# A change to a kernel

A Trainium2 kernel in raw Bass. Each change is traced through the code before it is run; then its result is given, and at the end why.

## The inputs

The reference program's inputs, by name, type and shape:

~~~text
x: float32 [64, 32, 512]
itok_B_0_15: int32 [64]
itok_B_0_31: int32 [64]
itok_Bx16_0_63: int32 [64, 16]
itok_B_207_1644: int32 [64]
L0_cond_weights: float32 [16, 32, 32]
L1_cond_weight: float32 [16, 512, 512]
L2_cond_weights: float32 [32, 32, 32]
L2_cond_biases: float32 [32, 1, 32]
L3_cond_Wq: float32 [4096, 512]
L3_cond_Wk: float32 [1024, 512]
L3_cond_Wv: float32 [1024, 512]
L3_cond_Wo: float32 [512, 4096]
L3_cond_q_norm_w: float32 [128]
L3_cond_k_norm_w: float32 [128]
L3_cond_k_cache: float32 [64, 32, 8, 128]
L3_cond_v_cache: float32 [64, 32, 8, 128]
~~~

## The kernel

This version passes the check below. Parts that the changes do not touch are left out, as marked.

~~~python
from contextlib import ExitStack
import numpy as np
import concourse.bass as bass
import concourse.mybir as mybir
ALU = mybir.AluOpType
ACT = mybir.ActivationFunctionType
F32 = mybir.dt.float32
F32R = mybir.dt.float32r
I32 = mybir.dt.int32
P = 128
B, S, HID = 64, 32, 512
ROWS = B * S
GB = P // S
G = B // GB
IC = HID // P
CONDS, SUBJ = 16, 32
D, HQ, HK = 128, 32, 8
REP = HQ // HK
PAGES, PSIZE, NPP = 64, 32, 16
L = NPP * PSIZE
KEYS = L + S
PPT = P // PSIZE
KVD = HK * D
RC = ROWS // 512
CB = B // RC
THETA, EPS = 10000.0, 1e-6
SCALE = 1.0 / float(np.sqrt(D))
MASKED = -1e30
PI = float(np.float32(3.1415925))
TWO_PI = (6.28125, float(np.float32(0.0019353071795864769 // 2**-21 * 2**-21)))
TWO_PI += (2 * np.pi - TWO_PI[0] - TWO_PI[1],)
ROUND = 1.5 * 2**23
def rope_frequencies():
    exponent = np.arange(0, D, 2, dtype=np.float32) / np.float32(D)
    f = (1.0 / THETA ** exponent.astype(np.float64)).astype(np.float32)
    return np.concatenate([f, f]).reshape(P, 1)
class Alloc:
    def __init__(self, nc, ctx, stage):
        self.nc, self.ctx, self.stage = nc, ctx, stage
    def sb(self, name, shape, dt=F32):
        return self.ctx.enter_context(self.nc.sbuf_tensor(f"{self.stage}_{name}", shape, dt))
    def ps(self, name, cols=512):
        return self.ctx.enter_context(self.nc.psum_tensor(f"{self.stage}_{name}", [P, cols], F32))
    def sem(self, name, n=None):
        if n is None:
            return self.ctx.enter_context(self.nc.semaphore(f"{self.stage}_{name}"))
        return [self.ctx.enter_context(self.nc.semaphore(f"{self.stage}_{name}{i}")) for i in range(n)]
def f32(ap):
    return ap.bitcast(F32)
def stage_maps_values(nc, x, weight1, cond, subj, w0, w2, bias2, wv, wq, wk, table, seqlens, freq, qw, kw, ident,
                      early, x3t_hi, x3t_lo, rope, w_nat, stat, v_index, x3_dram, vn_dram):
    QUADS = G // 4
    PAIRS = G // 2
    UNITS = IC * QUADS
    QB = 4 * GB
    QR = 4 * P
    CH = 4
    CA = CONDS // CH
# ... lines 59 to 67 stand in the diff
        subj_sb = a_.sb("subj_ids", [1, B], I32)
        bias_all = a_.sb("bias_all", [P, SUBJ])
        eye = a_.sb("eye", [P, S])
        quadrant = a_.sb("quadrant", [P, GB])
        diag2 = a_.sb("diag2", [P, G, P])
        bias = a_.sb("bias", [P, G])
        freq_sb = a_.sb("freq", [P, 1])
        wcol = a_.sb("wcol", [P, 4])
        seq_i = a_.sb("seq_i", [P, B], I32)
        seq_f = a_.sb("seq_f", [P, B])
        step_i = a_.sb("step_i", [P, S], I32)
        step_f = a_.sb("step_f", [P, S])
        row_i = a_.sb("row_i", [P, 1], I32)
        row_f = a_.sb("row_f", [P, 1])
        with nc.sbuf_tensor("maps_even", [P, CONDS, IC, P], F32) as even:
            pass
        wvt_hi = a_.sb("wvt_hi", [P, IC, KVD], F32R)
        with nc.sbuf_tensor("maps_wv_nat", [P, IC * KVD], F32) as wv_nat:
            pass
        wvt_lo = a_.sb("wvt_lo", [P, IC, KVD], F32R)
        odd = a_.sb("odd", [P, CONDS * IC * P])
        slots = [a_.sb(f"slots{n}", [P, GB, IC, P]) for n in range(SLOTS)]
        banks = [a_.ps(f"bank{n}") for n in range(8)]
        spare = w_nat.rearrange("p m e -> p (m e)")
        w0_all = spare[:, 0:512].rearrange("p (n d) -> p n d", d=S)
        w2_all = spare[:, 512:1536].rearrange("p (n d) -> p n d", d=S)
        x2 = [spare[:, 1536 + 512 * v:2048 + 512 * v].rearrange("p (g o) -> p g o", g=4) for v in range(2)]
        x3 = [spare[:, 0:512].rearrange("p (g o) -> p g o", g=4),
              stat.rearrange("p b h -> p (b h)")[:, 0:512].rearrange("p (g o) -> p g o", g=4)]
        xin = [early[:, (p + 1) * 2 * HID:(p + 2) * 2 * HID].rearrange("p (g t) -> p g t", g=2) for p in range(1, PAIRS + 1)]
        diag0 = early[:, 0:G * P].rearrange("p (g r) -> p g r", g=G)
        x1t = rope
        adapters = [even, odd.rearrange("p (a c o) -> p a c o", a=CONDS, c=IC)]
        v_out = [odd[:, u * KVD:(u + 1) * KVD].rearrange("p (q h d) -> p q h d", q=GB, d=D) for u in range(U)]
        pages = odd[:, U * KVD:U * KVD + B * NPP].bitcast(I32).rearrange("p (b n) -> p b n", b=B)
        l1_ps, l2_ps, turn_ps = banks[2:4], banks[4:6], banks[6:8]
        v_ps = banks[0:4]
        turns, angle, cosine, sine = (rope[:, n, :] for n in range(4))
        ids_loaded = a_.sem("ids_loaded")
        ids_ready = a_.sem("ids_ready")
        w0_loaded = a_.sem("w0_loaded")
        w2_loaded = a_.sem("w2_loaded")
        x_loaded = a_.sem("x_loaded", PAIRS)
        adapters_loaded = [a_.sem(f"adapters_loaded{v}", CH) for v in range(2)]
        wv_loaded = a_.sem("wv_loaded")
        small_loaded = a_.sem("small_loaded")
        pages_loaded = a_.sem("pages_loaded")
        w_nat_loaded = a_.sem("w_nat_loaded")
        ident_steps = a_.sem("ident_steps")
        diag_zero = a_.sem("diag_zero")
        eye_ready = a_.sem("eye_ready")
        w0_ready = a_.sem("w0_ready")
        w2_ready = a_.sem("w2_ready")
        diag0_by_dve = a_.sem("diag0_by_dve")
        diag0_by_act = a_.sem("diag0_by_act")
        diag2_ready = a_.sem("diag2_ready")
        bias_ready = a_.sem("bias_ready")
        ones_added = a_.sem("ones_added")
        x1_done = a_.sem("x1_done", 2)
        x1_kept = a_.sem("x1_kept", 2)
        slots_by_dve = a_.sem("slots_by_dve")
        slots_by_act = a_.sem("slots_by_act")
        slots_by_pool = a_.sem("slots_by_pool")
        l1_groups = a_.sem("l1_groups")
        x2_kept = a_.sem("x2_kept")
        l2_done = a_.sem("l2_done")
        x3_kept = a_.sem("x3_kept")
        x3_turned = a_.sem("x3_turned")
        x3_stored = a_.sem("x3_stored", 2)
        x3t_hi_ready = a_.sem("x3t_hi_ready")
        x3t_lo_ready = a_.sem("x3t_lo_ready")
        wv_hi_ready = a_.sem("wv_hi_ready")
        wv_ready = a_.sem("wv_ready")
        v_done = a_.sem("v_done", U)
        v_ready = a_.sem("v_ready", U)
        v_stored = a_.sem("v_stored", U)
        iotas = a_.sem("iotas")
        chain = a_.sem("chain")
        reduced = a_.sem("reduced")
        sines = a_.sem("sines")
        block = ctx.enter_context(nc.Block())
        def numbers(ids, etype, first, count, most):
            _, values = nc.values_load_multi_w_load_instructions(
                ids[0:1, first:first + count], engines=(etype,), min_val=0, max_val=most - 1,
# ... lines 152 to 158 stand in the diff
            if n % (4 * QUADS) < 2:
                engine.wait_ge(ones_added, (n // (4 * QUADS) + 1) * CH)
            if n >= SLOTS:
                engine.wait_ge(l1_groups, n - SLOTS + 1)
        def fill(copy, done, table, ids, n):
            for b in share(table, n):
                copy(slots[n % SLOTS][:, b].rearrange("p c o -> p (c o)"),
                     adapters[n // (4 * QUADS) % 2][:, bass.ds(ids[n % 4 * GB + b], 1)].rearrange("p a c o -> p (a c o)")).then_inc(done, 1)
        def rows_of(Q):
            return slice(Q * QR, (Q + 1) * QR)
        @block.sync
        def _(sp):
            def load_adapters(q):
                if q >= 2:
# ... lines 173 to 179 stand in the diff
            sp.dma_start(cond_sb[:], cond.rearrange("(o b) -> o b", o=1)).then_inc(ids_loaded, 16)
            sp.dma_start(subj_sb[:], subj.rearrange("(o b) -> o b", o=1)).then_inc(ids_loaded, 16)
            sp.dma_start(w0_all.rearrange("p n d -> p (n d)"), w0).then_inc(w0_loaded, 16)
            sp.dma_start(w2_all.rearrange("p n d -> p (n d)"), w2).then_inc(w2_loaded, 16)
            sp.dma_start(bias_all[:], bias2).then_inc(w2_loaded, 16)
            for p in range(PAIRS):
                sp.dma_start(xin[p], x.rearrange("b s t -> (b s) t")[p * 2 * P:(p + 1) * 2 * P].rearrange("(g p) t -> p g t", p=P)
                             ).then_inc(x_loaded[p], 16)
            load_adapters(0)
            load_adapters(1)
            sp.dma_start(seq_i[:], seqlens.rearrange("(o b) -> o b", o=1).to_broadcast([P, B])).then_inc(small_loaded, 16)
            sp.dma_start(freq_sb[:], freq).then_inc(small_loaded, 16)
            sp.dma_start(wcol[:, 0:1], qw.rearrange("(p o) -> p o", o=1)).then_inc(small_loaded, 16)
            sp.dma_start(wcol[:, 1:2], kw.rearrange("(p o) -> p o", o=1)).then_inc(small_loaded, 16)
            for half in (slice(0, 64), slice(64, P)):
                partner = slice(64 - half.start, P - half.start)
                sp.dma_start(wcol[half, 2:3], qw.rearrange("(p o) -> p o", o=1)[partner]).then_inc(small_loaded, 16)
                sp.dma_start(wcol[half, 3:4], kw.rearrange("(p o) -> p o", o=1)[partner]).then_inc(small_loaded, 16)
            for k in range(UNITS):
                q, Q = divmod(k, QUADS)
                sp.wait_ge(x3_kept, k + 1)
                sp.dma_start(x3_dram[rows_of(Q)].rearrange("(g p) t -> p g t", p=P)[:, :, q * P:(q + 1) * P], x3[k % 2]).then_inc(x3_stored[k % 2], 16)
                if k == 1:
                    load_adapters(2)
                if k == 5:
                    load_adapters(3)
                if k == 9:
# ... lines 207 to 213 stand in the diff
            sp.wait_ge(slots_by_act, copied(BY_ACT, done))
            sp.wait_ge(slots_by_pool, copied(BY_POOL, done))
            sp.dma_start(pages, table.rearrange("(o b) n -> o b n", o=1).to_broadcast([P, B, NPP])).then_inc(pages_loaded, 16)
            for v in range(2):
                sp.wait_ge(x3_stored[v], 16 * (UNITS // 2))
            sp.wait_ge(x3_turned, UNITS)
            load_head_weights(sp, wq, wk, w_nat, 0, w_nat_loaded)
            for g in range(G):
                u = g % U
                sp.wait_ge(v_ready[u], (g // U + 1) * 2)
                for b in range(GB):
                    sp.dma_start(vn_dram[g * GB + b].rearrange("q s h d -> s q (h d)"),
                                 v_out[u][b * S:(b + 1) * S].rearrange("s q h d -> s q (h d)")).then_inc(v_stored[u], 16)
            for u in range(U):
                sp.wait_ge(v_stored[u], 16 * GB * (G // U))
            sp.wait_ge(w_nat_loaded, 32)
# ... lines 230 to 240 stand in the diff
            def add_ones(q, j):
                pool.wait_ge(adapters_loaded[q % 2][j], 16 * (q // 2) + 16)
# ... lines 243 to 252 stand in the diff
            nc.gpsimd.memset(ident[:], 0.0).then_inc(ident_steps, 1)
            pool.wait_ge(ident_steps, 1)
            nc.gpsimd.affine_select(out=ident[:], in_=ident[:], compare_op=ALU.not_equal, fill=1.0,
                                    base=0, pattern=[[-1, P]], channel_multiplier=1).then_inc(ident_steps, 1)
            nc.gpsimd.memset(diag0, 0.0).then_inc(diag_zero, 1)
            nc.gpsimd.iota(step_i[:], pattern=[[1, S]], base=0, channel_multiplier=0).then_inc(iotas, 1)
            pool.wait_ge(iotas, 1)
            for c in range(PPT):
                nc.gpsimd.iota(row_i[c * PSIZE:(c + 1) * PSIZE], pattern=[[1, 1]], base=0,
                               channel_multiplier=1).then_inc(iotas, 1)
            pool.wait_ge(iotas, 1 + PPT)
# ... lines 264 to 277 stand in the diff
            copy = nc.vector.tensor_copy
            def maps0(Q):
                ids = numbers(cond_sb, mybir.EngineType.DVE, Q * QB, QB, CONDS)
                for g in range(4):
                    for b in range(GB):
                        rows = slice(b * S, (b + 1) * S)
# ... lines 284 to 295 stand in the diff
                copy(x1t[:, 0:2, p * 2 * P:(p + 1) * 2 * P], banks[p % 4 * 2].rearrange("p (c r) -> p c r", c=2)).then_inc(x1_kept[0], 1)
            def add_bias(k):
                Q = k % QUADS
                dve.wait_ge(l2_done, k + 1)
                if k >= 2:
# ... lines 301 to 307 stand in the diff
                q, Q = divmod(k, QUADS)
                dve.wait_ge(x3t_hi_ready, k + 1)
# ... lines 310 to 316 stand in the diff
            def fill_part(n):
                if n % 4 == 0:
                    Q = n // 4 % QUADS
                    ids[:] = numbers(cond_sb, mybir.EngineType.DVE, Q * QB, QB, CONDS)
                may_fill(dve, n)
                fill(copy, slots_by_dve, BY_DVE, ids, n)
            ids = [None] * QB
            dve.wait_ge(ids_loaded, 32)
            nc.vector.tensor_scalar(cond_sb[:], cond_sb[:], 0, CONDS - 1, ALU.max, ALU.min).then_inc(ids_ready, 1)
            nc.vector.tensor_scalar(subj_sb[:], subj_sb[:], 0, SUBJ - 1, ALU.max, ALU.min).then_inc(ids_ready, 1)
            dve.wait_ge(ident_steps, 2)
            for b in range(GB):
                rows = slice(b * S, (b + 1) * S)
                last = copy(eye[rows, :], ident[rows, b * S:(b + 1) * S])
            last.then_inc(eye_ready, 1)
            dve.wait_ge(eye_ready, 1)
            dve.wait_ge(w0_loaded, 16)
            nc.vector.tensor_tensor(w0_all, w0_all, eye[:].unsqueeze(1).to_broadcast([P, CONDS, S]), ALU.add).then_inc(w0_ready, 1)
            dve.wait_ge(diag_zero, 1)
            dve.wait_ge(w0_ready, 1)
            dve.wait_ge(ids_ready, 2)
            maps0(0)
            nc.vector.tensor_reduce(quadrant[:], ident.rearrange("p (b c) -> p b c", b=GB), mybir.AxisListType.X, ALU.add).then_inc(w2_ready, 1)
            dve.wait_ge(w2_loaded, 32)
            nc.vector.tensor_tensor(w2_all, w2_all, eye[:].unsqueeze(1).to_broadcast([P, SUBJ, S]), ALU.add).then_inc(w2_ready, 1)
            maps0(2)
# ... lines 343 to 365 stand in the diff
            dve.wait_ge(iotas, 1 + PPT)
            dve.wait_ge(l1_groups, 4 * UNITS)
            steps = [0]
            def then(instruction):
                steps[0] += 1
                instruction.then_inc(chain, 1)
                dve.wait_ge(chain, steps[0])
            nc_v = nc.vector
            then(nc_v.tensor_copy(seq_f[:], seq_i[:]))
            then(nc_v.tensor_copy(step_f[:], step_i[:]))
            then(nc_v.tensor_copy(row_f[:], row_i[:]))
            then(nc_v.tensor_scalar(wcol[0:64, 2:4], wcol[0:64, 2:4], -1.0, None, ALU.mult))
            shape = [P, B, S]
            then(nc_v.tensor_tensor(angle.rearrange("p (b s) -> p b s", b=B), seq_f.rearrange("p (b o) -> p b o", o=1).to_broadcast(shape),
                                    step_f.rearrange("p (o s) -> p o s", o=1).to_broadcast(shape), ALU.add))
            then(nc_v.tensor_scalar(angle, angle, freq_sb[:, 0:1], None, ALU.mult))
            then(nc_v.tensor_scalar(turns, angle, float(1 / (2 * np.pi)), ROUND, ALU.mult, ALU.add))
            then(nc_v.tensor_scalar(turns, turns, ROUND, None, ALU.subtract))
            for part in TWO_PI:
                then(nc_v.scalar_tensor_tensor(angle, turns, -part, angle, ALU.mult, ALU.add))
            then(nc_v.tensor_scalar(turns, angle, float(np.pi / 2), float(-2 * np.pi), ALU.is_gt, ALU.mult))
            then(nc_v.scalar_tensor_tensor(turns, angle, float(np.pi / 2), turns, ALU.add, ALU.add))
            for t in (angle, turns):
                steps[0] += 1
                nc_v.tensor_scalar(t, t, PI, -PI, ALU.min, ALU.max).then_inc(chain, 1)
                dve.wait_ge(chain, steps[0])
                dve.sem_inc(reduced, 1)
            dve.wait_ge(pages_loaded, 16)
            for c in range(PPT):
                rows = slice(c * PSIZE, (c + 1) * PSIZE)
                then(nc_v.tensor_scalar(v_index[rows, :, :], pages[rows, :, :].rearrange("p b (t c) -> p b t c", c=PPT)[:, :, :, c],
                                        float(PSIZE), row_f[rows, 0:1], ALU.mult, ALU.add))
            dve.wait_ge(x3_turned, UNITS)
            dve.wait_ge(x3_stored[1], 16 * (UNITS // 2))
            then(nc_v.tensor_copy(stat[:, :, HK], seq_f[:]))
            dve.wait_ge(sines, 2)
            for n, (src, w) in enumerate(((cosine, 0), (sine, 2), (cosine, 1), (sine, 3))):
                then(nc_v.tensor_scalar(rope[:, n, :], src, wcol[:, w:w + 1], None, ALU.mult))
        @block.scalar
        def _(act):
            def copy(out, in_):
                return nc.scalar.activation(out, in_, ACT.Copy)
            def maps0(Q):
                ids = numbers(cond_sb, mybir.EngineType.Activation, Q * QB, QB, CONDS)
                for g in range(4):
                    for b in range(GB):
                        rows = slice(b * S, (b + 1) * S)
                        last = copy(diag0[rows, Q * 4 + g, b * S:(b + 1) * S],
                                    w0_all[rows, bass.ds(ids[g * GB + b], 1), :].rearrange("p n d -> p (n d)"))
                    last.then_inc(diag0_by_act, 1)
            def keep_x1(p):
                act.wait_ge(x1_done[1], p + 1)
                copy(x1t[:, 2:4, p * 2 * P:(p + 1) * 2 * P], banks[p % 4 * 2 + 1].rearrange("p (c r) -> p c r", c=2)).then_inc(x1_kept[1], 1)
            def keep_x2(k):
                act.wait_ge(l1_groups, 4 * k + 4)
                if k >= 2:
                    act.wait_ge(l2_done, k - 1)
                copy(x2[k % 2].rearrange("p g o -> p (g o)"), l1_ps[k % 2][:]).then_inc(x2_kept, 1)
            def split_high(k):
                q, Q = divmod(k, QUADS)
# ... lines 426 to 432 stand in the diff
                     wv_nat[:, part]).then_inc(wv_hi_ready, 1)
            def fill_part(n):
                if n % 4 == 0:
                    Q = n // 4 % QUADS
                    ids[:] = numbers(cond_sb, mybir.EngineType.Activation, Q * QB, QB, CONDS)
                may_fill(act, n)
                fill(copy, slots_by_act, BY_ACT, ids, n)
            def keep_values(g):
                u = g % U
                act.wait_ge(v_done[u], g // U + 1)
                if g >= U:
                    act.wait_ge(v_stored[u], g // U * (16 * GB))
                for n in range(2):
                    copy(v_out[u][:, :, n, :], v_ps[2 * u + n].rearrange("p (q d) -> p q d", q=GB)).then_inc(v_ready[u], 1)
            ids = [None] * QB
            act.wait_ge(w0_ready, 1)
            act.wait_ge(diag_zero, 1)
            act.wait_ge(ids_ready, 2)
            maps0(1)
            maps0(3)
            for p in range(PAIRS):
                keep_x1(p)
            for n in range(SLOTS):
                fill_part(n)
            for k in range(UNITS):
                for n in range(4 * k + SLOTS, min(4 * (k + 1) + SLOTS, 4 * UNITS)):
                    fill_part(n)
                keep_x2(k)
# ... lines 461 to 468 stand in the diff
            split_high(UNITS - 1)
            for g in range(2, 10):
                keep_values(g)
            act.wait_ge(reduced, 2)
            nc.scalar.activation(sine, angle, ACT.Sin).then_inc(sines, 1)
            nc.scalar.activation(cosine, turns, ACT.Sin).then_inc(sines, 1)
            for g in range(10, G):
                keep_values(g)
        @block.tensor
        def _(pe):
            def layer0(p):
                pe.wait_ge(x_loaded[p], 16)
                Q, half = divmod(p, 2)
                pe.wait_ge(diag0_by_act if Q % 2 else diag0_by_dve, Q // 2 * 4 + half * 2 + 2)
                for n in range(2):
                    if p >= 4:
                        pe.wait_ge(x1_kept[n], p - 3)
                    bank = banks[p % 4 * 2 + n]
                    for c in range(2 * n, 2 * n + 2):
                        for g in range(2):
                            at = (c % 2) * 2 * P + g * P
                            last = nc.tensor.matmul(bank[:, at:at + P], xin[p][:, g, c * P:(c + 1) * P], diag0[:, 2 * p + g, :],
                                                    start=True, stop=True)
                    last.then_inc(x1_done[n], 1)
            def layer1(k):
                Q = k % QUADS
                if k == 0:
                    for n in range(2):
                        pe.wait_ge(x1_kept[n], PAIRS)
                if k >= 2:
                    pe.wait_ge(x2_kept, k - 1)
                for g in range(4):
                    n = 4 * k + g
                    pe.wait_ge(slots_by_dve, copied(BY_DVE, n + 1))
                    pe.wait_ge(slots_by_act, copied(BY_ACT, n + 1))
                    if share(BY_POOL, n):
                        pe.wait_ge(slots_by_pool, copied(BY_POOL, n + 1))
                    for c in range(IC):
                        for b in range(GB):
                            at = (Q * 4 + g) * P + b * S
                            last = nc.tensor.matmul(l1_ps[k % 2][b * S:(b + 1) * S, g * P:(g + 1) * P], x1t[:, c, at:at + S],
                                                    slots[n % SLOTS][:, b, c, :], start=(c == 0), stop=(c == IC - 1))
                    last.then_inc(l1_groups, 1)
            def layer2(k):
                Q = k % QUADS
                pe.wait_ge(x2_kept, k + 1)
                if k < QUADS:
                    pe.wait_ge(diag2_ready, 4 * Q + 4)
                if k >= 2:
                    pe.wait_ge(x3_kept, k - 1)
                for g in range(4):
                    last = nc.tensor.matmul(l2_ps[k % 2][:, g * P:(g + 1) * P], diag2[:, 4 * Q + g, :], x2[k % 2][:, g, :],
                                            start=True, stop=True)
                last.then_inc(l2_done, 1)
            def turn(k):
                pe.wait_ge(x3_kept, k + 1)
                if k >= 2:
                    pe.wait_ge(x3t_lo_ready, k - 1)
                for g in range(4):
                    last = nc.tensor.transpose(turn_ps[k % 2][:, g * P:(g + 1) * P], x3[k % 2][:, g, :], ident[:])
# ... lines 529 to 542 stand in the diff
                                                    start=(c == 0 and k == 0), stop=(c == IC - 1 and k == 2))
                last.then_inc(v_done[u], 1)
            for p in range(PAIRS):
                layer0(p)
            for k in range(UNITS):
                layer1(k)
                if k >= 1:
                    layer2(k - 1)
                if k >= 2:
                    turn(k - 2)
            values(0)
            layer2(UNITS - 1)
            turn(UNITS - 2)
            values(1)
            turn(UNITS - 1)
            for g in range(2, G):
                values(g)
def load_head_weights(sp, wq, wk, w_nat, h, loaded):
    sp.dma_start(w_nat[:, 0, :], wk[bass.ds(h, 1)].rearrange("h p c e -> p (h c e)")).then_inc(loaded, 16)
    sp.dma_start(w_nat[:, 1:, :], wq[bass.ds(h, 1)].rearrange("h p m c e -> p (h m) (c e)")).then_inc(loaded, 16)
def stage_projection(nc, wq, wk, ident, x3t_hi, x3t_lo, rope, w_nat, stat, qt_dram, kn_dram):
    with ExitStack() as ctx:
        a_ = Alloc(nc, ctx, "proj")
        M = 1 + REP
        TPH = RC * M
        RING = 5
        w_hi = [a_.sb(f"w_hi{u}", [P, M, IC, P], F32R) for u in range(2)]
        w_lo = [a_.sb(f"w_lo{u}", [P, M, IC, P], F32R) for u in range(2)]
        ones = a_.sb("ones", [P, P])
        raw = [a_.sb(f"raw{n}", [P, 512]) for n in range(2)]
        q_squares = [[a_.sb(f"q_squares{v}{r}", [P, 512]) for r in range(REP)] for v in range(2)]
        k_squares = a_.sb("k_squares", [P, 512])
        by_cos = [a_.sb(f"by_cos{n}", [P, 512]) for n in range(2)]
        by_sin = [a_.sb(f"by_sin{n}", [P, 512]) for n in range(2)]
        q_out = [a_.sb(f"q_out{n}", [P, CB, REP, S]) for n in range(2)]
        k_out = [a_.sb(f"k_out{n}", [P, CB, S]) for n in range(2)]
        k_rms = a_.sb("k_rms", [P, 512])
        stat_t = a_.sb("stat_t", [P, CB, S])
        proj_ps = [a_.ps(f"proj{k}") for k in range(RING)]
        ksum_ps = a_.ps("ksum")
        qsum_ps = a_.ps("qsum")
        w_loaded = a_.sem("w_loaded")
        w_hi_ready = a_.sem("w_hi_ready")
        w_ready = a_.sem("w_ready")
        ones_ready = a_.sem("ones_ready")
        proj_done = a_.sem("proj_done")
        raw_ready = a_.sem("raw_ready")
        swapped = a_.sem("swapped")
        squared = a_.sem("squared")
        ksum_done = a_.sem("ksum_done")
        qsum_done = a_.sem("qsum_done")
        k_mean = a_.sem("k_mean")
        k_root = a_.sem("k_root")
        k_scaled = a_.sem("k_scaled")
        inverted = a_.sem("inverted")
        stat_turned = a_.sem("stat_turned")
        stat_ready = a_.sem("stat_ready")
        products = a_.sem("products")
        rotated = a_.sem("rotated")
        q_stored = a_.sem("q_stored", 2)
        k_stored = a_.sem("k_stored", 2)
        block = ctx.enter_context(nc.Block())
        def heads(engine, head):
            for u in range(2):
                head(u, u, u == 0, False)
            with engine.Fori(1, HK // 2 - 1) as i:
                for u in range(2):
                    head(i * 2 + u, u, False, False)
            for u in range(2):
                head(HK - 2 + u, u, False, u == 1)
        @block.sync
        def _(sp):
            def head(h, u, first, last):
                if not last:
                    sp.wait_ge(w_ready, M)
                    sp.wait_ge(w_ready, h * M + M)
                    load_head_weights(sp, wq, wk, w_nat, h + 1, w_loaded)
                for rc in range(RC):
                    sp.wait_ge(rotated, h * TPH + (rc + 1) * M)
                    sp.dma_start(qt_dram[bass.ds(h, 1), :, rc * CB:(rc + 1) * CB, :].rearrange("h d b n -> d (h b n)"),
                                 q_out[rc % 2].rearrange("d b r s -> d (b r s)")).then_inc(q_stored[rc % 2], 16)
                    sp.wait_ge(k_scaled, h * RC + (rc + 1))
                    sp.dma_start(kn_dram[rc * CB:(rc + 1) * CB, :, bass.ds(h, 1), :].rearrange("b d h s -> d b (h s)"),
# ... lines 626 to 631 left out
        def _(pe):
# ... lines 633 to 645 left out
            def head(h, u, first, last_head):
                for t in range(TPH):
# ... lines 648 to 652 left out
                    for c in range(IC):
                        for k, (w, x) in enumerate(((w_hi, x3t_hi), (w_hi, x3t_lo), (w_lo, x3t_hi))):
                            last = nc.tensor.matmul(proj_ps[t % RING][:], w[u][:, m, c, :], x[:, c, rc * 512:(rc + 1) * 512],
                                                    start=(c == 0 and k == 0), stop=(c == IC - 1 and k == 2))
# ... lines 657 to 703 left out
        def _(dve):
# ... lines 705 to 708 left out
            def rotate(h, t, first):
                rc, m = divmod(t, M)
                cols = slice(rc * 512, (rc + 1) * 512)
# ... lines 712 to 731 left out
            def keep_q(h, rc, first):
# ... lines 733 to 738 left out
                nc.vector.tensor_copy(stat[:, c * CB:(c + 1) * CB, bass.ds(h if rc >= 0 else h - 1, 1)],
# ... lines 740 to 780 left out
def stage_attention(nc, table, v_cache, ident, stat, v_index, kt, kn_dram, qt_dram, vn_dram, ot_dram):
# ... lines 782 to 788 left out
    PARTS = [slice(0, 3), slice(3, 6), slice(6, 9), slice(9, 13), slice(13, NPP + 1)]
# ... lines 790 to 796 left out
    with ExitStack() as ctx:
# ... lines 798 to 852 left out
        def _(sp):
            sp.dma_start(pages_sb[:], table.rearrange("(o b) n -> o (b n)", o=1)).then_inc(pages_loaded, 16)
            sp.wait_ge(pages_ready, 1)
            def load_keys(v, b, i, first):
                _, pages = nc.values_load_multi_w_load_instructions(
                    pages_sb[0:1, bass.ds(b * NPP, NPP)], engines=(mybir.EngineType.SP,), min_val=0, max_val=PAGES - 1,
# ... lines 859 to 862 left out
                for n in range(NPP):
                    sp.dma_start(keys_raw[v][:, n], kt[bass.ds(pages[n], 1)].rearrange("n d h k -> d (n h) k")).then_inc(keys_loaded[v], 16)
                sp.dma_start(keys_raw[v][:, NPP], kn_dram[bass.ds(b, 1)].rearrange("b d h s -> d (b h) s")).then_inc(keys_loaded[v], 16)
                sp.dma_start(queries_raw[v][:], qt_dram[:, :, bass.ds(b, 1), :].rearrange("h d b n -> d h (b n)")).then_inc(keys_loaded[v], 16)
            def load_new_values(v, b, done, first):
                if not first:
                    sp.wait_ge(pages_loaded, 16)
                    sp.wait_ge(o_done, done * HK)
                sp.dma_start(new_values[v].rearrange("p h d -> p (h d)"),
                             vn_dram[bass.ds(b, 1)].rearrange("b q s h d -> (b q s) (h d)")).then_inc(new_loaded[v], 16)
            def store(v, i):
                sp.wait_ge(pages_loaded, 16)
                sp.wait_ge(o_ready, i * (N // GH) + (v + 1) * (HK // GH))
                sp.dma_start(ot_dram[bass.ds(i * 2 + v, 1)].rearrange("b d h n -> d (b h n)"),
# ... lines 877 to 899 left out
        def _(pool):
            nc.gpsimd.iota(key_no_i[:], pattern=[[1, L]], base=0, channel_multiplier=0).then_inc(iota_done, 1)
            v_rows = v_cache.rearrange("n k h d -> (n k) (h d)")
            def load(v, b, t):
                if t == 0:
                    nc.gpsimd.tensor_copy(v_rows_of[v][:], v_index[:, bass.ds(b, 1), :].rearrange("p b t -> p (b t)")).then_inc(index_ready, 1)
# ... lines 906 to 908 left out
                nc.gpsimd.indirect_dma_start(
                    values[v][:, t, :], None, v_rows,
                    bass.IndirectOffsetOnAxis(ap=v_rows_of[v][:, t:t + 1], axis=0)).then_inc(v_loaded[v], 16)
            def pair(i, first, last_pair):
                for n in range(N):
# ... lines 914 to 922 left out
                    if n % GH == GH - 1:
                        heads = slice(k - GH + 1, k + 1)
# ... lines 925 to 928 left out
            pair(0, True, False)
            with pool.Fori(1, PAIRS - 1) as i:
                pair(i, False, False)
            pair(PAIRS - 1, False, True)
        @block.tensor
        def _(pe):
            def scores(i, n):
# ... lines 936 to 941 left out
                for pages, cols in ((slice(0, FIRST), slice(LEFT, 512)), (slice(FIRST, NPP + 1), slice(512, LEFT + KEYS))):
# ... lines 943 to 963 left out
            def weigh(i, n):
# ... lines 965 to 977 left out
                if h % GH == GH - 1:
# ... lines 979 to 981 left out
                    for r in range(GH):
                        rows = slice(r * S, (r + 1) * S)
                        nc.tensor.matmul(o_ps[:, r * BANK:r * BANK + P], new_values[j][rows, h // GH, :], new_probs_t[g % 2][rows, :],
                                         start=False, stop=True, skip_group_check=True).then_inc(o_done, 1)
            def pair(i, first):
# ... lines 987 to 992 left out
            pair(0, True)
            with pe.Fori(1, PAIRS) as i:
                pair(i, False)
# ... lines 996 to 1001 left out
        def _(act):
# ... lines 1003 to 1009 left out
            def softmax(i, n):
                act.wait_ge(scores_masked, i * N + (n + 1))
                k = n % RING
                nc.scalar.activation(probs[:, k, :], probs[:, k, :], ACT.Exp, bias=low[k][:, 0:1], scale=-1.0,
# ... lines 1014 to 1031 left out
            def pair(i, first, last_pair):
# ... lines 1033 to 1047 left out
            pair(0, True, False)
            with act.Fori(1, PAIRS - 1) as i:
                pair(i, False, False)
            pair(PAIRS - 1, False, True)
# ... lines 1052 to 1054 left out
        def _(dve):
# ... lines 1056 to 1063 left out
            def columns(b, v):
                cols = stat[:, bass.ds(b, 1), :].rearrange("p b c -> p (b c)")
# ... lines 1066 to 1091 left out
            def pair(i, first, last_pair):
# ... lines 1093 to 1116 left out
            pair(0, True, False)
            with dve.Fori(1, PAIRS - 1) as i:
                pair(i, False, False)
            pair(PAIRS - 1, False, True)
            main_part(PAIRS, -2)
            main_part(PAIRS, -1)
def stage_output(nc, wo, ident, ot_dram, x3_dram, out):
    STEPS = RC * HK
    GC = 512 // P
    with ExitStack() as ctx:
# ... lines 1127 to 1148 left out
        def _(sp):
            def load_wo(v, h):
                sp.dma_start(wo_raw[v][:], wo[bass.ds(h, 1)].rearrange("h p r o -> p (h r) o")).then_inc(wo_loaded[v], 16)
            def load_o(rc, h):
                sp.dma_start(o_raw[h % 2].rearrange("d b r s -> d b (r s)"),
                             ot_dram[bass.ds(rc * CB, CB), :, h, :].rearrange("b d n -> d b n")).then_inc(o_loaded[h % 2], 16)
            def load_x3(rc, g):
                sp.dma_start(y[g % 2][:], x3_dram[bass.ds((rc * GC + g) * P, P)]).then_inc(x3_loaded[g % 2], 16)
# ... lines 1157 to 1171 left out
            def end_chunk(rc, more):
# ... lines 1173 to 1177 left out
                for g in range(GC):
# ... lines 1179 to 1182 left out
                    sp.dma_start(out[bass.ds((rc * GC + g) * P, P)], y[g % 2][:]).then_inc(y_stored[g % 2], 16)
# ... lines 1184 to 1200 left out
        def _(pe):
            def products(rc, h, first):
                pe.wait_ge(o_lo_ready, rc * HK + (h + 1))
                for g in range(GC):
                    if h == 0 and not first:
                        pe.wait_ge(y_ready, (rc - 1) * GC + (g + 1))
                    rows = slice(g * GB, (g + 1) * GB)
                    for r in range(REP):
                        hq = h * REP + r
                        for k, (o, w) in enumerate(((o_hi, wot_hi), (o_hi, wot_lo), (o_lo, wot_hi))):
                            last = nc.tensor.matmul(y_ps[g][:], o[h % 2][:, r, rows].rearrange("d b s -> d (b s)"), w[:, hq, :],
# ... lines 1212 to 1284 left out
LAYOUTS = {
    "L0_cond_weights": lambda a: np.tile(a.transpose(1, 0, 2).reshape(S, CONDS * S), (GB, 1)),
    "L1_cond_weight": lambda a: a.reshape(CONDS, IC, P, IC, P).transpose(1, 4, 0, 3, 2),
    "L2_cond_weights": lambda a: np.tile(a.transpose(1, 0, 2).reshape(S, SUBJ * S), (GB, 1)),
    "L2_cond_biases": lambda a: np.tile(a.reshape(SUBJ, S).T, (GB, 1)),
    "L3_cond_k_cache": lambda a: a.transpose(0, 3, 2, 1),
    "L3_cond_Wv": lambda a: a.reshape(KVD, IC, P).transpose(2, 1, 0),
    "L3_cond_Wk": lambda a: a.reshape(HK, D, IC, P).transpose(0, 3, 2, 1),
    "L3_cond_Wq": lambda a: a.reshape(HK, REP, D, IC, P).transpose(0, 4, 1, 3, 2),
    "L3_cond_Wo": lambda a: a.reshape(HID, HK, REP, D).transpose(1, 3, 2, 0),
}
def program(nc, ins, freq, out):
    (x, cond, subj, table, seqlens, w0, w1, w2, b2, wq, wk, wv, wo, qw, kw, kc, vc) = ins
# ... lines 1298 to 1300 left out
    vn_dram = scratch("v_new", [B, GB, S, HK // GB, D])
# ... lines 1302 to 1304 left out
    with ExitStack() as ctx:
        ident = ctx.enter_context(nc.sbuf_tensor("ident", [P, P], F32))
        w_nat = ctx.enter_context(nc.sbuf_tensor("w_nat", [P, 1 + REP, HID], F32))
        with nc.sbuf_tensor("stat", [P, B, HK + 1], F32) as stat, nc.sbuf_tensor("v_index", [P, B, PPT], I32) as v_index:
            with nc.sbuf_tensor("early", [P, 2 * IC * ROWS], F32) as early:
                pass
            with (nc.sbuf_tensor("x3t_hi", [P, IC, ROWS], F32R) as x3t_hi, nc.sbuf_tensor("x3t_lo", [P, IC, ROWS], F32R) as x3t_lo,
                  nc.sbuf_tensor("rope", [P, 4, ROWS], F32) as rope):
                stage_maps_values(nc, x, w1, cond, subj, w0, w2, b2, wv, wq, wk, table, seqlens, freq, qw, kw, ident,
                                  early, x3t_hi, x3t_lo, rope, w_nat, stat, v_index, x3_dram, vn_dram)
                stage_projection(nc, wq, wk, ident, x3t_hi, x3t_lo, rope, w_nat, stat, qt_dram, kn_dram)
            stage_attention(nc, table, vc, ident, stat, v_index, kc, kn_dram, qt_dram, vn_dram, ot_dram)
# ... lines 1317 to 1335 left out
~~~

## The check

Each version is built for the chip and then run in the instruction-level simulator with its race detector on. The run must end, and the outputs must be finite and agree with the reference within bounds. A version can fail by a data race, a semaphore race, a deadlock, NaN or inf, wrong values, a read of memory that it has not written, or a refusal by the build. The simulator fills memory that was never written with NaN and refuses most reads of bytes that still belong to an earlier tile.

## Change 1, to the kernel above

~~~diff
--- before.py
+++ after.py
@@ -59,9 +59,9 @@
     SLOTS = 3
     U = 2
     WP = IC * KVD // 512
-    BY_DVE = ((0, 1), (0, 1), (0, 1))
-    BY_ACT = ((2, 3), (2,), (2,))
-    BY_POOL = ((), (3,), (3,))
+    BY_DVE = (((0, 1), (0, 1), (0, 1), (0, 1, 2)), ((0, 1), (0, 1), (0, 1), (0, 1, 2)))
+    BY_ACT = (((2, 3), (2, 3), (2, 3), (3,)), ((2, 3), (2,), (2, 3), (3,)))
+    BY_POOL = (((), (), (), ()), ((), (3,), (), ()))
     with ExitStack() as ctx:
         a_ = Alloc(nc, ctx, "maps")
         cond_sb = a_.sb("cond_ids", [1, B], I32)
@@ -152,7 +152,7 @@
                 skip_runtime_bounds_check_because="VectorE has put every number between 0 and the table's last row")
             return values
         def share(table, n):
-            return table[2 if n >= 3 * 4 * QUADS else n % 2]
+            return table[n // (3 * 4 * QUADS)][n % 4]
         def copied(table, n):
             return sum(len(share(table, m)) for m in range(n))
         def may_fill(engine, n):
@@ -173,7 +173,6 @@
                     done = (q - 1) * 4 * QUADS
                     sp.wait_ge(slots_by_dve, copied(BY_DVE, done))
                     sp.wait_ge(slots_by_act, copied(BY_ACT, done))
-                    sp.wait_ge(slots_by_pool, copied(BY_POOL, done))
                 for j in range(CH):
                     sp.dma_start(adapters[q % 2][:, j * CA:(j + 1) * CA].rearrange("p a c o -> p (a c o)"),
                                  weight1[q, :, j * CA:(j + 1) * CA].rearrange("p a c o -> p (a c o)")).then_inc(adapters_loaded[q % 2][j], 16)
@@ -207,7 +206,6 @@
                     done = 3 * 4 * QUADS
                     sp.wait_ge(slots_by_dve, copied(BY_DVE, done))
                     sp.wait_ge(slots_by_act, copied(BY_ACT, done))
-                    sp.wait_ge(slots_by_pool, copied(BY_POOL, done))
                     sp.dma_start(wv_nat[:], wv.rearrange("p c k -> p (c k)")).then_inc(wv_loaded, 16)
             done = 4 * UNITS
             sp.wait_ge(slots_by_dve, copied(BY_DVE, done))
@@ -230,11 +228,11 @@
         @block.gpsimd
         def _(pool):
             copy = nc.gpsimd.tensor_copy
-            def maps2(Q):
-                subs = numbers(subj_sb, mybir.EngineType.Pool, Q * QB, QB, SUBJ)
-                for g in range(4):
+            def maps2(pair):
+                subs = numbers(subj_sb, mybir.EngineType.Pool, pair * 2 * GB, 2 * GB, SUBJ)
+                for g in range(2):
                     for b in range(GB):
-                        last = nc.gpsimd.tensor_tensor(diag2[:, Q * 4 + g, b * S:(b + 1) * S],
+                        last = nc.gpsimd.tensor_tensor(diag2[:, pair * 2 + g, b * S:(b + 1) * S],
                                                        w2_all[:, bass.ds(subs[g * GB + b], 1), :].rearrange("p n d -> p (n d)"),
                                                        quadrant[:, b:b + 1].to_broadcast([P, S]), ALU.mult)
                     last.then_inc(diag2_ready, 1)
@@ -243,10 +241,9 @@
                 part = adapters[q % 2][:, j * CA:(j + 1) * CA, q, :]
                 nc.gpsimd.tensor_tensor(part, part, ident[:].unsqueeze(1).to_broadcast([P, CA, P]), ALU.add).then_inc(ones_added, 1)
             def fill_part(n):
-                if n % 4 == 0:
+                if share(BY_POOL, n):
                     Q = n // 4 % QUADS
                     ids[:] = numbers(cond_sb, mybir.EngineType.Pool, Q * QB, QB, CONDS)
-                if share(BY_POOL, n):
                     may_fill(pool, n)
                     fill(copy, slots_by_pool, BY_POOL, ids, n)
             ids = [None] * QB
@@ -264,14 +261,17 @@
             pool.wait_ge(ident_steps, 2)
             pool.wait_ge(ids_ready, 2)
             pool.wait_ge(w2_ready, 2)
-            for Q in range(QUADS):
-                maps2(Q)
+            for pair in range(4):
+                maps2(pair)
             for j in range(CH):
                 add_ones(0, j)
+                maps2(4 + j)
             for n in range(4 * UNITS):
                 fill_part(n)
                 q, within = divmod(n, 4 * QUADS)
                 if within >= 2 * 4 and within % 2 == 1 and q + 1 < IC:
+                    if within == 2 * 4 + 1:
+                        pool.wait_ge(l1_groups, n - SLOTS + 1)
                     add_ones(q + 1, (within - 2 * 4) // 2)
         @block.vector
         def _(dve):
@@ -284,12 +284,12 @@
                         last = copy(diag0[rows, Q * 4 + g, b * S:(b + 1) * S],
                                     w0_all[rows, bass.ds(ids[g * GB + b], 1), :].rearrange("p n d -> p (n d)"))
                     last.then_inc(diag0_by_dve, 1)
-            def biases(Q):
-                subs = numbers(subj_sb, mybir.EngineType.DVE, Q * QB, QB, SUBJ)
-                for g in range(4):
+            def biases(pair):
+                subs = numbers(subj_sb, mybir.EngineType.DVE, pair * 2 * GB, 2 * GB, SUBJ)
+                for g in range(2):
                     for b in range(GB):
                         rows = slice(b * S, (b + 1) * S)
-                        last = copy(bias[rows, Q * 4 + g:Q * 4 + g + 1], bias_all[rows, bass.ds(subs[g * GB + b], 1)])
+                        last = copy(bias[rows, pair * 2 + g:pair * 2 + g + 1], bias_all[rows, bass.ds(subs[g * GB + b], 1)])
                 last.then_inc(bias_ready, 1)
             def keep_x1(p):
                 dve.wait_ge(x1_done[0], p + 1)
@@ -301,7 +301,7 @@
                     dve.wait_ge(x3_turned, k - 1)
                     dve.wait_ge(x3_stored[k % 2], 16 * (k // 2))
                 if k < QUADS:
-                    dve.wait_ge(bias_ready, Q + 1)
+                    dve.wait_ge(bias_ready, 2 * Q + 2)
                 nc.vector.tensor_tensor(x3[k % 2], l2_ps[k % 2].rearrange("p (g o) -> p g o", g=4),
                                         bias[:, Q * 4:(Q + 1) * 4].unsqueeze(2).to_broadcast([P, 4, P]), ALU.add).then_inc(x3_kept, 1)
             def split_low(k):
@@ -310,7 +310,7 @@
                 nc.vector.tensor_tensor(x3t_lo[:, q, rows_of(Q)], turn_ps[k % 2][:], f32(x3t_hi[:, q, rows_of(Q)]),
                                         ALU.subtract).then_inc(x3t_lo_ready, 1)
             def split_wv(j):
-                part = slice(j * 512, (j + 1) * 512)
+                part = slice((j % IC * 2 + j // IC) * 512, (j % IC * 2 + j // IC + 1) * 512)
                 dve.wait_ge(wv_hi_ready, j + 1)
                 nc.vector.tensor_tensor(wvt_lo.rearrange("p c k -> p (c k)")[:, part], wv_nat[:, part], f32(wvt_hi.rearrange("p c k -> p (c k)")[:, part]),
                                         ALU.subtract).then_inc(wv_ready, 1)
@@ -343,23 +343,29 @@
             for p in range(4):
                 keep_x1(p)
             biases(0)
+            biases(1)
             for p in range(4, PAIRS):
                 keep_x1(p)
+                biases(p - 2)
             for n in range(SLOTS):
                 fill_part(n)
             for k in range(UNITS):
                 for n in range(4 * k + SLOTS, min(4 * (k + 1) + SLOTS, 4 * UNITS)):
                     fill_part(n)
-                if k + 1 < QUADS:
-                    biases(k + 1)
+                    if n == 4 * k + SLOTS and k >= 3:
+                        split_low(k - 3)
+                if k < 2:
+                    biases(6 + k)
                 if k >= 1:
                     add_bias(k - 1)
-                if k >= 2:
-                    split_low(k - 2)
                 if k >= 3 * QUADS:
-                    for j in range(2):
-                        split_wv((k - 3 * QUADS) * 2 + j)
+                    split_wv(k - 3 * QUADS)
+            split_low(UNITS - 3)
+            split_wv(4)
+            split_wv(5)
             split_low(UNITS - 2)
+            split_wv(6)
+            split_wv(7)
             add_bias(UNITS - 1)
             split_low(UNITS - 1)
             dve.wait_ge(small_loaded, 16 * 8)
@@ -426,7 +432,7 @@
                 act.wait_ge(x3_turned, k + 1)
                 copy(x3t_hi[:, q, rows_of(Q)], turn_ps[k % 2][:]).then_inc(x3t_hi_ready, 1)
             def split_wv(j):
-                part = slice(j * 512, (j + 1) * 512)
+                part = slice((j % IC * 2 + j // IC) * 512, (j % IC * 2 + j // IC + 1) * 512)
                 if j == 0:
                     act.wait_ge(wv_loaded, 16)
                 copy(wvt_hi.rearrange("p c k -> p (c k)")[:, part],
@@ -461,8 +467,9 @@
                 if k >= 2:
                     split_high(k - 2)
                 if k >= 3 * QUADS:
-                    for j in range(2):
-                        split_wv((k - 3 * QUADS) * 2 + j)
+                    split_wv(k - 3 * QUADS)
+            for j in range(4, WP):
+                split_wv(j)
             keep_values(0)
             split_high(UNITS - 2)
             keep_values(1)
@@ -529,14 +536,14 @@
                 last.then_inc(x3_turned, 1)
             def values(g):
                 u = g % U
-                if g == 0:
-                    pe.wait_ge(wv_ready, WP)
                 if g % 4 == 0:
                     pe.wait_ge(x3t_lo_ready, 3 * QUADS + g // 4 + 1)
                 if g >= U:
                     pe.wait_ge(v_ready[u], g // U * 2)
                 rows = slice(g * P, (g + 1) * P)
                 for n in range(2):
+                    if g == 0:
+                        pe.wait_ge(wv_ready, (n + 1) * IC)
                     for c in range(IC):
                         for k, (xs, w) in enumerate(((x3t_hi, wvt_hi), (x3t_hi, wvt_lo), (x3t_lo, wvt_hi))):
                             last = nc.tensor.matmul(v_ps[2 * u + n][:], xs[:, c, rows], w[:, c, n * 512:(n + 1) * 512],
~~~

### Trace

1. Hunks in diff order.
   - The BY_* tables become [2][4], and `share` becomes `table[n // (3 * 4 * QUADS)][n % 4]`.
   - `load_adapters` and the wv load lose their `slots_by_pool` waits.
   - Pool `maps2` works per pair (diag2, diag2_ready). `fill_part` loads ids only where Pool has a share. `maps2(4 + j)` is interleaved with `add_ones(0, j)`. A `l1_groups` wait is added at within 9.
   - DVE `biases` works per pair (bias, bias_ready), and the `add_bias` threshold becomes 2Q+2.
   - `split_wv` on DVE and ACT gets permuted 512-column parts (wv_nat, wvt_hi, wvt_lo, wv_hi_ready, wv_ready).
   - The DVE main loop and tail are reordered: `split_low` lags by 3, and `split_wv` runs one per trip with a tail.
   - ACT runs `split_wv` one per trip, then 4..7.
   - PE `values(0)` waits `wv_ready` per half.

2. Constants: GB = 4, G = 16, QUADS = 4, UNITS = 16, PAIRS = 8, IC = 4, SLOTS = 3, WP = 8. Fills run n = 0..63.
   - For n < 48 row 0 applies: DVE (0,1) with ACT (2,3), or at n%4 = 3 DVE (0,1,2) with ACT (3). Pool has nothing.
   - For n = 48..63 only n%4 = 1 differs: DVE (0,1), ACT (2,), Pool (3,).
   - Each b in 0..3 is written exactly once in every case, so no slot part is unwritten.

3. Are the removed `slots_by_pool` waits needed? `load_adapters(2)` and `(3)` use done = 16 and 32, and the wv load uses 48. `copied(BY_POOL, 48)` is 0, so the waits were already satisfied at zero.
   - Pool's own `add_ones` on those tiles precedes the DMA through `engine.wait_ge(ones_added, ...)` in the DVE and ACT fills at n%16 = 0, whose slot counts sp waits on. Ordered.

4. Pool fills are n = 49, 53, 57, 61. At n = 49, 49%16 = 1 < 2, so `may_fill` waits `ones_added` 16 and `l1_groups` 47. The former also covers Pool reading bytes that another Pool instruction wrote, which the Trainium skill's GPSIMD page says program order alone does not order between the cores. Ids are loaded at the same n with Q = n // 4 % 4, and `ids[n % 4 * GB + b]` indexes 4+3 = 7 of 16. Sound.

5. Can the new Pool wait close a cycle?
   - n = 9 waits `l1_groups` 7: groups 0..6 need fills 0..6 and the first four `add_ones`, all earlier on Pool.
   - n = 25 waits 23: fills to 22 need `ones_added` 8, supplied at n = 9..15. The layer2 calls on that path need diag2, finished before the Pool loop.
   - n = 41 waits 39: fills to 38 need `ones_added` 12, supplied at n = 25..31.
   - `add_ones(2, j)` waits on `load_adapters(2)`, which sp issues after `x3_kept` 2; `add_ones(3, j)` needs `x3_kept` 6. Both are met by much earlier layer1 work. No cycle.

6. `maps2`: pairs 0..3, then 4..7, each with two increments, total 16; PE waits `4 * Q + 4`. Pair index pair*2+g covers 0..15, and ids pair*8 .. pair*8+7 match.
   - `biases`: calls 0, 1, then p-2 = 2..5, then 6 and 7 at k = 0, 1, total 8. `add_bias(0)` waits 2 and `add_bias(3)` waits 8, all issued earlier on DVE. Closed.

7. `split_wv` part: j = 0..3 gives blocks 0, 2, 4, 6 (columns 0:512 of c = 0..3); j = 4..7 gives 1, 3, 5, 7. So `wv_ready` 4 covers n = 0 and 8 covers n = 1. wv_nat and wvt_lo appear to share space, but DVE writes a part only after `wv_hi_ready` j+1 and at the part it reads. ACT and DVE use the same permutation.

8. `split_low` in the loop: it fires at n = 4k+3 for k = 3..15. At k = 15 the range is (63, 64), so n = 63 still fires `split_low(12)`. The loop covers 0..12 and the tail 13, 14, 15.
   - Middle trip k = 8: `split_low(5)` waits `x3t_hi_ready` 6, from `split_high(5)` on ACT at trip 7. That waits `x3_turned` 6, from `turn(5)` on PE at trip 7, before `layer1(8)`.
   - PE at trip 8 runs `turn(6)`, which waits `x3t_lo_ready` 5, i.e. `split_low(4)` at DVE trip 7. No cycle, and turn_ps is not overwritten early.

9. The tail, engine by engine.
   - PE after the loop: the last turn was `turn(13)` at k = 15. Then come `values(0)`, `layer2(UNITS - 1)`, `turn(UNITS - 2)`, `values(1)`.
   - DVE after the loop: `split_low(UNITS - 3)`, `split_wv(4)`, `split_wv(5)`, `split_low(UNITS - 2)`, `split_wv(6)`, `split_wv(7)`.
   - ACT after the loop: `split_wv` 4..7, `keep_values(0)`, `split_high(UNITS - 2)`.

10. Can `values(0)` finish? `pe.wait_ge(x3t_lo_ready, 3 * QUADS + g // 4 + 1)` asks for 13, met by `split_low(12)`. For n = 0, `wv_ready` 4 is met by j = 0..3 at DVE trips 12..15. For n = 1, `pe.wait_ge(wv_ready, (n + 1) * IC)` asks for 8.
    - DVE continues: `split_low(13)` needs `x3t_hi_ready` 14, from ACT `split_high(13)` at trip 15 after `turn(13)`. Met.
    - `split_wv(4)` and `split_wv(5)` follow, so `wv_ready` stands at 6.
    - Next is `split_low(14)`, with `dve.wait_ge(x3t_hi_ready, k + 1)` = 15.

11. Who raises `x3t_hi_ready` to 15? Only `split_high(14)` on ACT, with `act.wait_ge(x3_turned, k + 1)` = 15. That fifteenth increment comes from `turn(14)`, which PE issues after `values(0)` and `layer2(15)`. PE is held inside `values(0)` at `wv_ready` 8 while it stands at 6.
    - ACT is held as well: `keep_values(0)` waits `v_done[0]` 1, which `values(0)` posts at its end, and `split_high(14)` stands behind it.

12. Does anything else break the ring? `wv_ready` is incremented only by DVE `split_wv`. Calls 6 and 7 stand behind `split_low(14)` in the DVE stream, and an engine's sequencer does not pass its own wait. Before the change, the DVE loop ran `split_wv` j = 0..7 at k = 12..15, ahead of `split_low(14)`, so the old wait on WP could be met. The ring is: PE `values(0)` → DVE `split_wv(6)` → DVE `split_low(14)` → ACT `split_high(14)` → PE `turn(14)` → PE `values(0)`.

13. Remaining places before that point: banks 0 and 1 for `values(0)` were last read by `keep_x1`, and `layer1(0)` waited `x1_kept` 8 for both halves. No earlier race is found in steps 3 to 8. The ring depends on no timing, so it is met on every schedule. The forecast is a hang at the end of the first stage, with PE waiting for `wv_ready` 8 at value 6, DVE for `x3t_hi_ready` 15 at 14, and ACT for `v_done[0]` 1 at 0.

Verdict before the run: it deadlocks (chance of passing: 2 in 100).

### Result

The version deadlocked.

~~~text
DeadlockException: Deadlock detected!
simulate(): machine quiescent with 38 timeline(s) still parked — deadlock:
  core 0 I-127: parked on SemWait { wait: SyncWait { sync_type: semaphore, id: 144, ant_name: Some("maps_x3_kept"), wait_mode: sem_ge_imm, wait_value: Some(16), wait_reg: None }, receive_overhead_ns: 0 }
  core 0 I-3781: parked on SemWait { wait: SyncWait { sync_type: semaphore, id: 148, ant_name: Some("maps_x3t_hi_ready"), wait_mode: sem_ge_imm, wait_value: Some(15), wait_reg: None }, receive_overhead_ns: 7 }
  core 0 I-5645: parked on SemWait { wait: SyncWait { sync_type: semaphore, id: 152, ant_name: Some("maps_v_done0"), wait_mode: sem_ge_imm, wait_value: Some(1), wait_reg: None }, receive_overhead_ns: 8 }
[cut]
~~~

## Trying a fix

Steps 10 to 12 found it: DVE is parked at `maps_x3t_hi_ready` 15 and ACT at `maps_v_done0` 1; the `maps_x3_kept` 16 wait fits sp, and PE's line is cut. `wv_ready` 8 must come before `split_low(UNITS - 2)`, so `split_wv(6)` and `split_wv(7)` move ahead.

~~~diff
--- before.py
+++ after.py
@@ -364,7 +364,7 @@
             split_wv(4)
             split_wv(5)
-            split_low(UNITS - 2)
             split_wv(6)
             split_wv(7)
+            split_low(UNITS - 2)
             add_bias(UNITS - 1)
             split_low(UNITS - 1)
~~~

ACT raises `wv_hi_ready` to 8 before `keep_values(0)`, so DVE can bring `wv_ready` to 8 without `turn(14)`. Then `values(0)`, `layer2(15)`, `turn(14)`, `split_high(14)` and `split_low(14)` follow in order. No count or space changes, and the per-half waits stay. The remaining risk is a race later in the kernel that the deadlock hid; the reads of both halves and the reuse of banks 2 and 3 trace as ordered. Chance of passing: 90 in 100.

The patched version passed the check.

The run confirms that this order lets the first stage finish and that no later fault trips the check; the patched version was not run on a chip. The patch cures the ring. It gives up only the placing of `split_low(UNITS - 2)` between the fifth-to-sixth and the last two `split_wv` calls; the per-half waits and the lagged `split_low` stay. No run tested those hunks alone. No other printed place needs the same mend.

## Why change 1 failed

The rule follows from the code's in-order engine streams: an increment that a consumer needs may not stand behind a wait on work that the same consumer issues later. Before the change, the DVE loop posted all eight `wv_ready` increments ahead of the tail. A chip would hang too: the Trainium skill's "Debugging Trainium Hangs" lists unsatisfiable semaphore waits as a cause.

The trace in hindsight. Steps 10 to 12 decided it, and they hold: the count of four calls in trips 12 to 15 plus two in the tail is right, and so is the ring through DVE and ACT back to PE. The PE wait that step 13 forecasts is not among the printed lines, so the message does not confirm it directly. The pass of the patched version found no fault in the Pool, `maps2`, `biases` and earlier `split_low` changes of steps 2 to 8; it settles nothing about the chip.

To carry over. When work is moved from a loop into a tail, write out each engine's tail order and check that every increment a consumer waits for stands ahead of any wait that, directly or through another engine, needs work the consumer issues after its own wait.
